# A change to a kernel

A Trainium2 kernel in raw Bass. Each change is traced through the code before it is run; then its result is given, and at the end why.

## The inputs

The reference program's inputs, by name, type and shape:

~~~text
x: float32 [100000, 64]
src: int32 [50000]
dst: int32 [50000]
edge_attr_32: float32 [50000, 32]
edge_type_16: int32 [50000]
L0_gnn_W: float32 [64, 64]
L0_gnn_b: float32 [64]
L1_gnn_We: float32 [32, 64]
L1_gnn_be: float32 [64]
L1_gnn_W1: float32 [64, 64]
L1_gnn_b1: float32 [64]
L1_gnn_W2: float32 [64, 64]
L1_gnn_b2: float32 [64]
L1_gnn_eps_gin: float32 []
L1_gnn_gamma: float32 [64]
L1_gnn_beta: float32 [64]
L2_gnn_W: float32 [64, 64]
L2_gnn_b: float32 [64]
L3_gnn_relation_weight: float32 [16, 64, 64]
L3_gnn_relation_embed: float32 [16, 64]
L3_gnn_W1: float32 [64, 64]
L3_gnn_W2: float32 [64, 64]
~~~

## The kernel

This version passes the check below. Parts that the changes do not touch are left out, as marked.

~~~python
import concourse.bass as bass
from concourse import mybir
from contextlib import ExitStack
P = 128
N, E, D, ED, R = 100000, 50000, 64, 32, 16
NI = 28
NBLK = 28
BLK = P * NI
NPAD = NBLK * BLK
J = 14
NG = 28
GE = P * J
EPAD = NG * GE
EF = EPAD // P
W = NI * D
GW = J * D
TABLE = NG * J
# ... lines 18 to 20 left out
MASKS = 2 * R + 1
QUARTERS = ((0, 512), (512, 512), (1024, 512), (1536, 256))
FRONT = 16
# ... lines 24 to 26 left out
MIN_NORM = 1e-15
MAX_NORM = 1.0 - 0.004
SLOTS = 4
# ... lines 30 to 32 left out
    def __init__(self, sem, bodies, unit=1):
        self.sem, self.bodies, self.unit, self.base = sem, bodies, unit, {}
        at = 0
        for phase, trips in PHASES:
# ... lines 37 to 39 left out
    def value(self, phase, k, n):
        return k * (self.bodies[phase] * self.unit) + (self.base[phase] + n) * self.unit
# ... lines 42 to 46 left out
        self.engine, self.sem, self.base, self.n, self.k, self.per = engine, sem, 0, 0, None, 0
# ... lines 48 to 61 left out
def gnn_kernel(nc, x, src, dst, eattr, etype, W0, b0, We, be, W1, b1, W2, b2, eps_gin, gamma, beta,
               WL2, bL2, RW, REmb, WA, WB, out):
    f32, i32 = mybir.dt.float32, mybir.dt.int32
    ALU, ACT, AX = mybir.AluOpType, mybir.ActivationFunctionType, mybir.AxisListType
    ctx = ExitStack()
    with ctx:
# ... lines 68 to 79 left out
        dst_d = dram("dst_d", [FRONT + EPAD + FRONT], i32)
        src_d = dram("src_d", [EPAD], i32)
        typ_d = dram("typ_d", [EPAD], i32)
        ea_d = dram("edge_attr_d", [EPAD, ED])
# ... lines 84 to 96 left out
        X = [sb(f"X{i}", [P, W]) for i in range(SLOTS)]
        A = [sb(f"A{i}", [P, W]) for i in range(SLOTS)]
        H = [sb(f"H{i}", [P, W]) for i in range(SLOTS)]
        C = [sb(f"C{i}", [P, W]) for i in range(2)]
        TT = sb("TT", [P, W])
        HT = sb("HT", [P, W])
        G = [sb(f"G{i}", [P, GW]) for i in range(SLOTS)]
        GB = [sb(f"GB{i}", [P, GW]) for i in range(2)]
        ix = [sb(f"ix{i}", [P, J], i32) for i in range(SLOTS)]
# ... lines 106 to 109 left out
        ST = sb("ST", [D, P + 1])
# ... lines 111 to 118 left out
        cont = sb("cont", [P, TABLE])
# ... lines 120 to 127 left out
        hmT = sb("hmT", [D, NG * P])
# ... lines 129 to 135 left out
        st = sb("st", [P, 12, NI])
        ident = sb("ident", [P, P])
        ones = sb("ones", [P, P])
        bd0, bd1, bd2, bdL2, bdA, bdB = (sb(n, [P, P]) for n in ("bd0", "bd1", "bd2", "bdL2", "bdA", "bdB"))
# ... lines 140 to 144 left out
        gam = sb("gam", [P, D])
        bet = sb("bet", [P, D])
# ... lines 147 to 151 left out
        zi = sb("zi", [1, EPAD - E], i32)
        negf = sb("negf", [1, FRONT])
        bounds = sb("bounds", [1, NG], i32)
        boundf = sb("boundf", [1, NG])
        evenf = sb("evenf", [1, NG])
# ... lines 157 to 163 stand in the diff
        ranks = H[0][:, 0:TABLE]
        cnts, sums0 = H[1][:, 0:NPAD // P], H[2][:, 0:NPAD // P]
        onesN = H[3][:, 0:NPAD // P]
# ... lines 167 to 172 stand in the diff
        NODE = ("node0", "node1", "node2", "node3")
        EDGE = ("edge0", "edge1", "edge2", "edge3")
        GATHER = ("edge0", "edge1", "edge2")
        def signal(name, bodies, unit=1):
            return Signal(sem(name), bodies, unit)
# ... lines 178 to 182 left out
        block_done = signal("block_done", {p: 4 for p in ("norm0",) + NODE})
        z_ready = signal("z_ready", {"node0": 4, "node1": 4, "node2": 4, "node3": 8})
# ... lines 185 to 189 left out
        op_full = signal("op_full", ROUNDS)
        u_full = signal("u_full", {"node0": 4, "node1": 4, "node2": 4, "node3": 8})
        LN = {"norm0": 4, "node0": 4, "node1": 8, "node2": 4}
        centered = signal("centered", {p: 2 * n for p, n in LN.items()})
        squared = signal("squared", {p: 2 * n for p, n in LN.items()})
# ... lines 195 to 203 stand in the diff
        ix_ready = signal("ix_ready", {**{p: 4 for p in GATHER}, "logits": 2})
        rows_ready = signal("rows_ready", {p: 4 for p in ("degree",) + EDGE})
        tails_ready = signal("tails_ready", {p: 4 for p in EDGE})
        tails_turned = signal("tails_turned", {p: 4 for p in EDGE})
        carry_ready = signal("carry_ready", {p: 4 for p in EDGE})
        carry_turned = signal("carry_turned", {p: 4 for p in EDGE})
# ... lines 210 to 250 left out
        sort_moved = sem("sort_moved")
# ... lines 252 to 259 left out
        def rotate(engine, parts, steps=None):
            trips = NG // 4
            low = min(lag for _, lag, _ in parts)
            high = max(lag for _, lag, _ in parts)
            def at(k, s, i):
                for part, lag, _ in parts:
                    if i is None:
                        back = (s - lag) // 4
                        part(k + back if back else k, (s - lag) % 4, None)
                    elif 0 <= i - lag < NG:
                        part((i - lag) // 4, (i - lag) % 4, i - lag)
            for i in range(min(low, 0), 4):
                at(None, None, i)
            with engine.Fori(1, trips - 1) as k:
                if steps:
                    steps.body(k - 1, 4 * sum(n for _, _, n in parts))
                for s in range(4):
                    at(k, s, None)
                if steps:
                    steps.body_end(trips - 2)
            for i in range(4 * (trips - 1), NG + max(high, 0)):
                at(None, None, i)
        def layer(engine, together, apart, steps=None):
# ... lines 283 to 293 left out
        def rows(t):
            return t[:, 0:W].rearrange("p (i d) -> p i d", d=D)
        def half_of(t, half):
            return t[:, half * W // 2:(half + 1) * W // 2]
        def spread(t, n, d=D):
            return t.unsqueeze(2).broadcast_to([P, n, d])
# ... lines 300 to 311 left out
        def _(sp):
            n = [0]
            def weight(to, frm):
                sp.dma_start(to, frm).then_inc(weights_in, 16)
# ... lines 316 to 318 left out
            def copy(to, frm):
                sp.dma_start(to, frm).then_inc(copied, 16)
# ... lines 321 to 334 left out
            sp.dma_start(ew[:, 0:EF].bitcast(i32), dst_r[FRONT:FRONT + EPAD].rearrange("(p i) -> p i", i=EF)).then_inc(given_in, 16)
            sp.dma_start(att[:, 0:EF].bitcast(i32), dst_r[FRONT - 1:FRONT - 1 + EPAD].rearrange("(p i) -> p i", i=EF)).then_inc(given_in, 16)
# ... lines 337 to 390 left out
            def load(phase, after=None):
                def part(k, s, i):
                    before = stored[s].value(phase, k, 0)
                    if i is None or i >= SLOTS:
                        sp.wait_ge(stored[s].sem, before)
                    if after and i != NBLK - 1:
                        late = (s + 1) % SLOTS
                        late_k = k if s + 1 < SLOTS else k + 1
                        sp.wait_ge(scattered[late].sem, scattered[late].value(after, late_k, J))
                    elif after:
                        sp.wait_ge(scattered[s].sem, scattered[s].value(after, k, J))
                    for buf, frm in FEED[phase]:
                        if i == NBLK - 1 and frm is x:
                            lo = (NBLK - 1) * BLK
                            sp.dma_start(buf[s][0:TAIL_P, :], x[lo:lo + TAIL_P * NI, :].rearrange("(p i) d -> p (i d)", i=NI)
                                         ).then_inc(loaded[s].sem, 16)
                            sp.dma_start(buf[s][TAIL_P:TAIL_P + 1, 0:TAIL_I * D],
                                         x[lo + TAIL_P * NI:N, :].rearrange("(p i) d -> p (i d)", i=TAIL_I)).then_inc(tail_io, 16)
                        else:
                            sp.dma_start(buf[s][:, :], node_rows(frm, k * 4 + s)).then_inc(loaded[s].sem, 16)
                return part
            def store(phase):
                def part(k, s, i):
                    sp.wait_ge(block_done.sem, block_done.value(phase, k, s + 1))
                    for buf, to in DRAIN[phase]:
                        if i == NBLK - 1 and to is out:
                            lo = (NBLK - 1) * BLK
                            sp.dma_start(out[lo:lo + TAIL_P * NI, :].rearrange("(p i) d -> p (i d)", i=NI), buf[s][0:TAIL_P, :]
                                         ).then_inc(stored[s].sem, 16)
                            sp.dma_start(out[lo + TAIL_P * NI:N, :].rearrange("(p i) d -> p (i d)", i=TAIL_I),
                                         buf[s][TAIL_P:TAIL_P + 1, 0:TAIL_I * D]).then_inc(tail_io, 16)
                        else:
                            sp.dma_start(node_rows(to, k * 4 + s), buf[s][:, :]).then_inc(stored[s].sem, 16)
                return part
            def attributes(k, s, i):
                if i is None or i >= 2:
                    back = (k, s - 2) if s >= 2 else (k - 1, s + 2)
                    sp.wait_ge(ea_turned.sem, ea_turned.value("edge1", back[0], back[1] + 1))
                sp.dma_start(EAb[s % 2], edge_view(ea_d, k * 4 + s, ED)).then_inc(ea_loaded[s % 2].sem, 16)
# ... lines 430 to 432 left out
                    sp.wait_ge(gb_used.sem, gb_used.value("edge3", back[0], back[1] + 1))
                sp.dma_start(GB[s % 2][:, :], edge_view(gs_d, k * 4 + s, D)).then_inc(ea_loaded[s % 2].sem, 16)
            def layer_io(n, extra):
                edge, node = f"edge{n}", f"node{n}"
# ... lines 437 to 444 left out
                for s in range(SLOTS):
                    sp.wait_ge(stored[s].sem, stored[s].end(node))
            rotate(sp, [(load("norm0"), 0, 0), (store("norm0"), 2, 0)])
            for s in range(SLOTS):
                sp.wait_ge(stored[s].sem, stored[s].end("norm0"))
# ... lines 450 to 452 left out
            def type_load(h, g):
                by_parity = typ_jp[bass.ds(g * J, J), :].rearrange("(i a) p -> a i p", a=2)
                for a in range(2):
                    sp.dma_start(X[h][a * D:(a + 1) * D, 0:GW].rearrange("q (i p) -> q i p", p=P),
                                 by_parity[a:a + 1].broadcast_to([D, J // 2, P])).then_inc(types_in[h].sem, 16)
            for h in range(2):
                type_load(h, h)
            def logits_body(k, last=False):
                for h in range(2):
                    sp.wait_ge(gathered[2 * h].sem, gathered[2 * h].value("logits", k, J))
                    sp.dma_start(edge_view(gs_d, k * 2 + h, D), G[2 * h][:, :]).then_inc(gs_stored[h].sem, 16)
# ... lines 464 to 474 left out
            sp.dma_start(m_d[FRONT:].rearrange("(p i) -> p i", i=EF), f2[:, :]).then_inc(flat_stored, 16)
            sp.wait_ge(flat_stored, 16 * 8)
            sp.dma_start(f3[:, :], m_d[FRONT - 1:FRONT - 1 + EPAD].rearrange("(p i) -> p i", i=EF)).then_inc(flat_in, 16)
            sp.dma_start(view3(dF), pgj(m_d, FRONT)).then_inc(flat_in, 16)
            sp.dma_start(view3(pF), pgj(m_d, FRONT - 1)).then_inc(flat_in, 16)
# ... lines 480 to 486 left out
            sp.dma_start(hmT[:, :], hm_d.rearrange("g p -> (g p)").unsqueeze(0).broadcast_to([D, NG * P])).then_inc(flat_in, 16)
# ... lines 488 to 492 left out
        def _(pool):
# ... lines 494 to 520 left out
            def scatter(phase, width=D, to=agg):
                def part(k, s, i):
                    hold(pool, rows_ready.sem, rows_ready.value(phase, k, s + 1))
                    for j in range(J):
                        pool.indirect_dma_start(to, bass.IndirectOffsetOnAxis(ap=wx[s][:, j:j + 1], axis=0),
                                                G[s][:, j * width:(j + 1) * width], None,
                                                bounds_check=N - 1, oob_is_err=False).then_inc(scattered[s].sem, 16)
                return part
            def fetch(phase, k, s, nth):
                hold(pool, ix_ready.sem, ix_ready.value(phase, k, nth))
# ... lines 531 to 534 left out
            def gather(phase):
                def part(k, s, i):
                    if i is None or i >= SLOTS:
                        hold(pool, scattered[s].sem, scattered[s].value(phase, k, 0))
                    fetch(phase, k, s, s + 1)
# ... lines 540 to 546 left out
            with pool.If(flag):
# ... lines 548 to 552 left out
                for to, frm in copies:
                    pool.dma_start(to, frm).then_inc(sort_moved, 16)
                pool.wait_ge(sort_moved, 16 * len(copies))
            with pool.Else():
                pool.dma_start(ea_r[0:E, :].rearrange("(a b) d -> a (b d)", a=400),
                               eattr.rearrange("(a b) d -> a (b d)", a=400)).then_inc(sort_load, 16)
                pool.dma_start(ea_r[E:, :].rearrange("(p a) d -> p (a d)", p=16),
                               A[0][0:16, 0:(EPAD - E) * ED // 16]).then_inc(sort_load, 16)
                pool.wait_ge(sort_load, 32)
                with pool.Fori(0, TABLE) as t:
                    here = dst_r[bass.ds(FRONT + t * P, P)]
                    pool.dma_start(dcol[:, :], here.unsqueeze(1)).then_inc(sort_load, 16)
                    pool.dma_start(drow[:, :], here.unsqueeze(0).broadcast_to([P, P])).then_inc(sort_load, 16)
# ... lines 566 to 569 left out
                    pool.indirect_dma_start(deg_d, bass.IndirectOffsetOnAxis(ap=cidx[:, 0:1], axis=0), newc[:, :], None,
                                            bounds_check=NPAD - 1, oob_is_err=False).then_inc(sort_new, 16)
# ... lines 572 to 574 left out
                pool.dma_start(tails_d[0:P].unsqueeze(1), col[:, 0:1]).then_inc(sort_row, 16)
                pool.wait_ge(sort_row, 16)
                pool.dma_start(row[0:1, 0:P], tails_d[0:P].unsqueeze(0)).then_inc(sort_row, 16)
                pool.wait_ge(sort_summed, 2)
                pool.dma_start(tails_d[P:2 * P].unsqueeze(0), row[0:1, P:2 * P]).then_inc(sort_row, 16)
                pool.wait_ge(sort_row, 48)
                pool.dma_start(col[:, 1:2], tails_d[P:2 * P].unsqueeze(1)).then_inc(sort_row, 16)
# ... lines 582 to 584 left out
                with pool.Fori(0, TABLE) as t:
                    pool.dma_start(dcol[:, :], dst_r[bass.ds(FRONT + t * P, P)].unsqueeze(1)).then_inc(sort_load, 16)
                    pool.dma_start(scol[:, :], src_r[bass.ds(t * P, P)].unsqueeze(1)).then_inc(sort_load, 16)
                    pool.dma_start(tcol[:, :], typ_r[bass.ds(t * P, P)].unsqueeze(1)).then_inc(sort_load, 16)
                    pool.dma_start(erow[:, :], ea_r[bass.ds(t * P, P), :]).then_inc(sort_load, 16)
                    hold(pool, sort_load, t * 64 + (32 + 32 * TABLE + 64))
# ... lines 591 to 601 stand in the diff
            pool.wait_ge(filled, 16 * NBLK)
            for edge, before in (("edge0", "norm0"), ("edge1", "node0"), ("edge2", "node1")):
                for s in range(SLOTS):
                    pool.wait_ge(stored[s].sem, stored[s].end(before))
                rotate(pool, [(gather(edge), 0, 0), (scatter(edge), 1, 0)])
            for s in range(SLOTS):
                pool.wait_ge(stored[s].sem, stored[s].end("node2"))
# ... lines 609 to 622 left out
        def _(pe):
# ... lines 624 to 630 left out
            def flat_turns(n):
                pe.wait_ge(turn_in, n)
                nc.tensor.transpose(TP[0][0:1, 0:P], col[:, 0:1], ident[:, :])
                nc.tensor.transpose(TP[0][0:1, P:2 * P], col[:, 1:2], ident[:, :]).then_inc(ready_tab, 1)
                pe.wait_ge(turn_in, n + 1)
                nc.tensor.transpose(TP[1][:, 0:1], row[0:1, 2 * P:3 * P], ident[0:1, 0:1]).then_inc(ready_tab, 1)
            flat_turns(2)
            pe.wait_ge(even_in, 1)
            def turn(src_tile, q):
                lo, width = QUARTERS[q]
# ... lines 641 to 643 left out
            def one_round(phase, k, r, src_tile, bd, brow):
                def product(q):
                    pe.wait_ge(tt_full.sem, tt_full.value(phase, k, 4 * r + q + 1))
                    lo, width = QUARTERS[q]
                    for c in range(0, width, P):
                        if brow is not None:
                            nc.tensor.matmul(OP[q][:, c:c + P], ones[0:1, :], brow[0:1, 0:P], start=True, stop=False)
                        ins = nc.tensor.matmul(OP[q][:, c:c + P], TT[:, lo + c:lo + c + P], bd[:, :],
                                               start=brow is None, stop=True)
                    ins.then_inc(op_full.sem, 1)
                for q in range(4):
                    turn(src_tile, q)
                    if q:
                        product(q - 1)
                product(3)
            def mlp_round(phase, k, r, src_tile):
                def hidden(q):
                    pe.wait_ge(tt_full.sem, tt_full.value(phase, k, 4 * r + q + 1))
                    lo, width = QUARTERS[q]
                    nc.tensor.matmul(MP[q % 2][:, 0:width], bd1[:, :], TT[:, lo:lo + width],
                                     start=True, stop=True).then_inc(mp_full.sem, 1)
                def product(q):
                    pe.wait_ge(ht_full.sem, ht_full.value(phase, k, 4 * r + q + 1))
                    lo, width = QUARTERS[q]
# ... lines 668 to 672 left out
                for q in range(4):
                    turn(src_tile, q)
                    if q:
                        hidden(q - 1)
                    if q > 1:
                        product(q - 2)
# ... lines 679 to 691 stand in the diff
                            one_round(phase, k, s, A[s], bd0, BR0)
                        elif phase == "node1":
                            mlp_round(phase, k, s, A[s])
                        else:
                            one_round(phase, k, s, A[s], bdL2, BRL2)
                return part
# ... lines 698 to 706 stand in the diff
                    pe.wait_ge(ea_loaded[s % 2].sem, ea_loaded[s % 2].value("edge1", k, s // 2 + 1))
                    if wait_rounds and (i is None or i >= 4):
                        back = (k, s - 3) if s >= 3 else (k - 1, s + 1)
                        pe.wait_ge(u_full.sem, u_full.value("node1", back[0], back[1] + 1))
                    for a in range(4):
                        w = min(P, J * ED - a * P)
                        ins = nc.tensor.transpose(OP[0][0:w, a * P:(a + 1) * P], EAb[s % 2][:, a * P:a * P + w], ident[:, :])
                    ins.then_inc(ea_turned.sem, 1)
                    pe.wait_ge(et_full.sem, et_full.value("edge1", k, s + 1))
                    for a in range(4):
                        w = min(P, J * ED - a * P)
                        to = MP[a // 2][:, (a % 2) * 256:(a % 2) * 256 + 2 * w]
                        nc.tensor.matmul(to, ones[0:1, :], BRE[0:1, 0:2 * w], start=True, stop=False)
                        ins = nc.tensor.matmul(to, ET[0:w, a * P:(a + 1) * P], bdE[0:w, 0:2 * w], start=False, stop=True)
                    ins.then_inc(ea_done.sem, 1)
# ... lines 722 to 732 stand in the diff
            pe_layer(2)
            with pe.Fori(0, NG // 2) as k:
                for h in range(2):
                    for turn_no, side in enumerate((1, 0)):
                        s = 2 * h + side
                        pe.wait_ge(gathered[s].sem, gathered[s].value("logits", k, J))
# ... lines 739 to 759 left out
            nc.tensor.transpose(MP[0][0:NG, 0:P], hmc[:, :], ident[:, :]).then_inc(ready_tab, 1)
            pe_layer(3)
        @block.scalar
        def _(act):
            act.wait_ge(consts, 1)
# ... lines 765 to 777 stand in the diff
                w = J * ED - 3 * P
                nc.scalar.activation(ET[0:w, 3 * P:4 * P], OP[0][0:w, 3 * P:4 * P], ACT.Copy).then_inc(et_full.sem, 1)
            def one_round(phase, k, r, to, order):
                base = 4 * r
                def turned(q):
                    lo, width = QUARTERS[q]
                    act.wait_ge(tp_full.sem, tp_full.value(phase, k, base + q + 1))
                    nc.scalar.activation(TT[:, lo:lo + width], TP[q % 2][:, 0:width], ACT.Copy).then_inc(tt_full.sem, 1)
                def hidden(q):
                    lo, width = QUARTERS[q]
# ... lines 788 to 790 left out
                def result(q):
                    lo, width = QUARTERS[q]
                    act.wait_ge(op_full.sem, op_full.value(phase, k, base + q + 1))
                    ins = nc.scalar.activation(to[:, lo:lo + width], OP[q][:, 0:width], ACT.Copy)
                    if q == 3:
                        ins.then_inc(u_full.sem, 1)
                        if phase == "node0":
                            act.wait_ge(u_full.sem, u_full.value(phase, k, r + 1))
                for item in order:
# ... lines 800 to 839 stand in the diff
                def apart():
                    if n == 1:
                        rotate(act, [(attributes, -1, 0)])
                    rotate(act, blocks(n, 0))
# ... lines 844 to 848 left out
            with act.Fori(0, NG // 2) as k:
                for h in range(2):
                    for turn_no, side in enumerate((1, 0)):
                        for q, (lo, width) in enumerate(HALVES):
                            act.wait_ge(tp_full.sem, tp_full.value("logits", k, 4 * h + 2 * turn_no + q + 1))
                            nc.scalar.activation(H[side][:, lo:lo + width], TP[q][:, 0:width], ACT.Copy).then_inc(tt_full.sem, 1)
# ... lines 855 to 868 left out
        def _(dve):
# ... lines 870 to 882 left out
            with dve.Else():
                sort = Steps(dve, sort_step)
# ... lines 885 to 913 left out
                sort(v.tensor_scalar(sums0[:, :], sums0[:, :], col[:, 1:2], None, ALU.add))
                dve.sem_inc(sort_summed, 1)
                with dve.Fori(0, TABLE) as t:
                    sort.body(t, 4)
                    dve.wait_ge(sort_old, t * 16 + 16 * (TABLE + 1))
# ... lines 919 to 925 stand in the diff
            def view3(t):
                return t[:, :].rearrange("p (g j) -> p g j", j=J)
            def edges(t, g):
                return t[:, bass.ds(g * J, J)]
# ... lines 930 to 987 left out
            step(v.reciprocal(dinv[:, :], dinv[:, :]))
            step(v.tensor_scalar_max(rdeg[:, :], rdeg[:, :], 1.0))
            step(v.reciprocal(rdeg[:, :], rdeg[:, :]))
            dve.wait_ge(weights_in, 16 * N_WEIGHTS)
# ... lines 992 to 1010 stand in the diff
                step(v.scalar_tensor_tensor(out=rows(H[s]), in0=rows(C[s % 2]), scalar=0.0, in1=spread(st[:, 0, :], NI),
                                            op0=ALU.max, op1=ALU.mult))
            def block_ready(phase, k, s, i):
                dve.wait_ge(loaded[s].sem, loaded[s].value(phase, k, LOADS[phase]))
                if i == NBLK - 1 and phase in TAIL_IO:
# ... lines 1016 to 1032 stand in the diff
                    if phase != "edge3":
                        dve.wait_ge(gathered[s].sem, gathered[s].value(phase, k, J))
                    else:
                        if i is None or i >= SLOTS:
# ... lines 1037 to 1041 left out
                    step(v.tensor_copy(wx[s][:, :], edges(widx, g)))
                    if phase == "edge1":
                        dve.wait_ge(ea_done.sem, ea_done.value(phase, k, s + 1))
# ... lines 1045 to 1070 stand in the diff
                    block_ready(phase, k, s, i)
                    if phase == "node0":
                        step(v.tensor_tensor(A[s][:, :], A[s][:, :], H[s][:, :], ALU.add))
                        step(v.tensor_tensor(rows(A[s]), rows(A[s]), spread(nodes(dinv, b), NI), ALU.mult))
                    elif phase == "node1":
                        step(v.scalar_tensor_tensor(out=A[s][:, :], in0=H[s][:, :], scalar=eps1[:, 0:1], in1=A[s][:, :],
                                                    op0=ALU.mult, op1=ALU.add))
                    elif phase == "node2":
                        step(v.tensor_tensor(rows(A[s]), rows(A[s]), spread(nodes(rdeg, b), NI), ALU.mult))
                    else:
                        step(v.tensor_tensor(C[s % 2][:, :], A[s][:, :], H[s][:, :], ALU.mult))
                        step(v.tensor_tensor(A[s][:, :], A[s][:, :], H[s][:, :], ALU.add))
                        dve.sem_inc(z_ready.sem, 1)
                    dve.sem_inc(z_ready.sem, 1)
                return part
# ... lines 1086 to 1151 stand in the diff
            dve_layer(2)
            def pair_indices(h, g):
                step(v.tensor_copy(ix[2 * h + 1][:, :], edges(dst_t, g)))
                step(v.tensor_copy(ix[2 * h][:, :], edges(src_t, g)))
# ... lines 1156 to 1158 left out
            def logits_body(k, last):
                for h in range(2):
                    dve.wait_ge(types_in[h].sem, types_in[h].value("logits", k, 2))
                    for turn_no, side in enumerate((1, 0)):
                        dve.wait_ge(tt_full.sem, tt_full.value("logits", k, 4 * h + 2 * turn_no + 2))
                        for r in range(R + side):
                            nth = h * MASKS + turn_no * (R + 1) + r + 1
                            if r >= 4:
                                dve.wait_ge(mask_used.sem, mask_used.value("logits", k, nth - 4))
                            elif turn_no and r == 0:
                                dve.wait_ge(mask_used.sem, mask_used.value("logits", k, nth - 1))
# ... lines 1170 to 1243 left out
~~~

## The check

Each version is built for the chip and then run in the instruction-level simulator with its race detector on. The run must end, and the outputs must be finite and agree with the reference within bounds. A version can fail by a data race, a semaphore race, a deadlock, NaN or inf, wrong values, a read of memory that it has not written, or a refusal by the build. The simulator fills memory that was never written with NaN and refuses most reads of bytes that still belong to an earlier tile.

## Change 1, to the kernel above

~~~diff
--- before.py
+++ after.py
@@ -157,7 +157,7 @@
         even = sb("even", [1, 1], i32)
         ok, okr = sb("ok", [P, 1]), sb("okr", [P, 1])
         in_order = sb("in_order", [1, 1], i32)
-        dcol, scol, tcol, cidx, pidx, pidx2 = (ix[0][:, i:i + 1] for i in range(6))
+        dcol, scol, tcol, cidx, pidx, pidx_front = (ix[0][:, i:i + 1] for i in range(6))
         drow, drowf, ahead = G[0][:, 0:P].bitcast(i32), G[1][:, 0:P], G[2][:, 0:P]
         dcolf, oldc, newc, same = (G[3][:, 8 * i:8 * i + w] for i, w in enumerate((1, 1, 1, 4)))
         erow = G[0][:, P:P + ED]
@@ -167,6 +167,7 @@
         TP = [ctx.enter_context(nc.psum_tensor(f"TP{i}", [P, 512], f32)) for i in range(2)]
         MP = [ctx.enter_context(nc.psum_tensor(f"MP{i}", [P, 512], f32)) for i in range(2)]
         OP = [ctx.enter_context(nc.psum_tensor(f"OP{i}", [P, 512], f32)) for i in range(4)]
+        TURNED_TAILS, TURNED_CARRY = OP[3][0:D, 256:256 + P], OP[3][:, 256 + P:256 + P + D]
         BR0, BR2, BRL2 = (brows[0:1, P * i:P * (i + 1)] for i in range(3))
         BRE = brows[0:1, 3 * P:]
         MASKED = [C[i // 2][:, (i % 2) * GW:(i % 2 + 1) * GW] for i in range(4)]
@@ -195,9 +196,8 @@
         var_ready = signal("var_ready", LN)
         std_ready = signal("std_ready", LN)
         usquared = signal("usquared", {"node0": 4})
+        unorm = signal("unorm", {"node0": 4})
         unorm2 = signal("unorm2", {"node0": 4})
-        unorm = signal("unorm", {"node0": 4})
-        uclamp = signal("uclamp", {"node0": 4})
         utanh = signal("utanh", {"node0": 4})
         gathered = [signal(f"gathered{i}", {**{p: J for p in GATHER}, "logits": J}, 16) for i in range(SLOTS)]
         scattered = [signal(f"scattered{i}", {p: J for p in ("degree",) + EDGE}, 16) for i in range(SLOTS)]
@@ -591,11 +591,11 @@
                     pool.indirect_dma_start(oldc[:, :], None, start_d, bass.IndirectOffsetOnAxis(ap=dcol[:, 0:1], axis=0)
                                             ).then_inc(sort_old, 16)
                     hold(pool, sort_placed, t + 1)
-                    for to, index, frm in ((dst_d.unsqueeze(1), pidx2, dcol), (src_d.unsqueeze(1), pidx, scol),
-                                           (typ_d.unsqueeze(1), pidx, tcol), (ea_d, pidx, erow)):
+                    for to, index, last, frm in ((dst_d.unsqueeze(1), pidx_front, FRONT + EPAD - 1, dcol),
+                                                 (src_d.unsqueeze(1), pidx, EPAD - 1, scol),
+                                                 (typ_d.unsqueeze(1), pidx, EPAD - 1, tcol), (ea_d, pidx, EPAD - 1, erow)):
                         pool.indirect_dma_start(to, bass.IndirectOffsetOnAxis(ap=index[:, 0:1], axis=0), frm[:, :], None,
-                                                bounds_check=FRONT + EPAD - 1 if to is not ea_d and index is pidx2 else EPAD - 1,
-                                                oob_is_err=False).then_inc(sort_moved, 16)
+                                                bounds_check=last, oob_is_err=False).then_inc(sort_moved, 16)
                     hold(pool, sort_moved, t * 64 + 64)
             pool.sem_inc(ordered, 1)
             rotate(pool, [(scatter("degree", 1, deg_d), 0, 0)])
@@ -679,13 +679,14 @@
                 hidden(3)
                 product(2)
                 product(3)
+            def second_round(k, s, i):
+                pe.wait_ge(z_ready.sem, z_ready.value("node3", k, 2 * s + 2))
+                one_round("node3", k, 2 * s + 1, C[s % 2], bdB, None)
             def rounds(phase):
                 def part(k, s, i):
                     if phase == "node3":
                         pe.wait_ge(z_ready.sem, z_ready.value(phase, k, 2 * s + 1))
                         one_round(phase, k, 2 * s, A[s], bdA, None)
-                        pe.wait_ge(z_ready.sem, z_ready.value(phase, k, 2 * s + 2))
-                        one_round(phase, k, 2 * s + 1, C[s % 2], bdB, None)
                     else:
                         pe.wait_ge(z_ready.sem, z_ready.value(phase, k, s + 1))
                         if phase == "node0":
@@ -698,9 +699,9 @@
             def carries(phase):
                 def part(k, s, i):
                     hold(pe, tails_ready.sem, tails_ready.value(phase, k, s + 1))
-                    nc.tensor.transpose(TP[0][0:D, 0:P], G[s][:, (J - 1) * D:J * D], ident[:, :]).then_inc(tails_turned.sem, 1)
+                    nc.tensor.transpose(TURNED_TAILS, G[s][:, (J - 1) * D:J * D], ident[:, :]).then_inc(tails_turned.sem, 1)
                     hold(pe, carry_ready.sem, carry_ready.value(phase, k, s + 1))
-                    nc.tensor.transpose(TP[1][:, 0:D], ST[:, 0:P], ident[0:D, 0:D]).then_inc(carry_turned.sem, 1)
+                    nc.tensor.transpose(TURNED_CARRY, ST[:, 0:P], ident[0:D, 0:D]).then_inc(carry_turned.sem, 1)
                 return part
             def attributes(wait_rounds):
                 def part(k, s, i):
@@ -722,11 +723,14 @@
                 return part
             def pe_layer(n):
                 edge, node = f"edge{n}", f"node{n}"
+                def second(lag):
+                    return [(second_round, lag, 0)] if n == 3 else []
                 def together():
-                    rotate(pe, [(carries(edge), 0, 0), (rounds(node), 2, 0)] + ([(attributes(True), -1, 0)] if n == 1 else []))
+                    rotate(pe, [(rounds(node), 2, 0), (carries(edge), 0, 0)] + second(2)
+                           + ([(attributes(True), -1, 0)] if n == 1 else []))
                 def apart():
                     rotate(pe, [(carries(edge), 0, 0)] + ([(attributes(False), -1, 0)] if n == 1 else []))
-                    rotate(pe, [(rounds(node), 0, 0)])
+                    rotate(pe, [(rounds(node), 0, 0)] + second(0))
                 layer(pe, together, apart)
             pe_layer(0)
             pe_layer(1)
@@ -765,13 +769,18 @@
             act.wait_ge(weights_in, 16 * N_WEIGHTS)
             act.wait_ge(sqrt_in, 1)
             nc.scalar.activation(dinv[:, :], dinv[:, :], ACT.Sqrt).then_inc(sqrt_out, 1)
-            def norm(phase, k, s, nth):
+            def squares(phase, k, s, nth):
                 for half in range(2):
                     act.wait_ge(centered.sem, centered.value(phase, k, 2 * nth + half - 1))
                     nc.scalar.activation(half_of(H[s], half), half_of(C[s % 2], half), ACT.Square).then_inc(squared.sem, 1)
+            def deviation(phase, k, s, nth):
                 act.wait_ge(var_ready.sem, var_ready.value(phase, k, nth))
                 nc.scalar.activation(st[:, 1, :], st[:, 0, :], ACT.Sqrt, scale=1.0 / D, bias=lneps[:, 0:1]).then_inc(std_ready.sem, 1)
-            rotate(act, [(lambda k, s, i: norm("norm0", k, s, s + 1), 0, 0)])
+            def squares_of(phase, nth=1, of=1):
+                return lambda k, s, i: squares(phase, k, s, of * s + nth)
+            def deviation_of(phase, nth=1, of=1):
+                return lambda k, s, i: deviation(phase, k, s, of * s + nth)
+            rotate(act, [(squares_of("norm0"), 0, 0), (deviation_of("norm0"), 0, 0)])
             def attributes(k, s, i):
                 act.wait_ge(ea_turned.sem, ea_turned.value("edge1", k, s + 1))
                 nc.scalar.activation(ET[:, 0:3 * P], OP[0][:, 0:3 * P], ACT.Copy)
@@ -800,40 +809,37 @@
                     {"t": turned, "h": hidden, "r": result}[item[0]](int(item[1]))
             MLP_ORDER = ("t0", "t1", "h0", "t2", "h1", "r0", "t3", "h2", "r1", "h3", "r2", "r3")
             ORDER = ("t0", "t1", "r0", "t2", "r1", "t3", "r2", "r3")
-            def lengths(k, s):
+            def lengths(k, s, i):
                 act.wait_ge(unorm2.sem, unorm2.value("node0", k, s + 1))
                 nc.scalar.activation(st[:, 3, :], st[:, 2, :], ACT.Sqrt).then_inc(unorm.sem, 1)
-                act.wait_ge(uclamp.sem, uclamp.value("node0", k, s + 1))
-                nc.scalar.activation(st[:, 5, :], st[:, 4, :], ACT.Tanh).then_inc(utanh.sem, 1)
+                act.wait_ge(unorm.sem, unorm.value("node0", k, s + 1))
+                nc.scalar.activation(st[:, 5, :], st[:, 3, :], ACT.Tanh).then_inc(utanh.sem, 1)
             def rounds(phase):
                 def part(k, s, i):
                     if phase == "node3":
                         one_round(phase, k, 2 * s, A[s], ORDER)
                         one_round(phase, k, 2 * s + 1, H[s], ORDER)
-                    elif phase == "node1":
-                        one_round(phase, k, s, A[s], MLP_ORDER[:5])
-                    elif phase == "node2":
-                        one_round(phase, k, s, A[s], ORDER[:5])
                     else:
-                        one_round(phase, k, s, A[s], ORDER)
+                        one_round(phase, k, s, A[s], (MLP_ORDER if phase == "node1" else ORDER)[:5])
+                return part
+            def rest(phase):
+                def part(k, s, i):
+                    one_round(phase, k, s, A[s], (MLP_ORDER if phase == "node1" else ORDER)[5:])
+                    if phase == "node0":
                         nc.scalar.activation(H[s][:, :], A[s][:, :], ACT.Square).then_inc(usquared.sem, 1)
                 return part
-            def rest(phase):
-                def part(k, s, i):
-                    one_round(phase, k, s, A[s], MLP_ORDER[5:] if phase == "node1" else ORDER[5:])
-                return part
-            def norms(phase, nth, of):
-                return lambda k, s, i: norm(phase, k, s, of * s + nth)
             def blocks(n, lag, extra=()):
+                node = f"node{n}"
+                if n == 3:
+                    return [(rounds(node), lag, 0)]
+                norms = 2 if n == 1 else 1
+                parts = [(rounds(node), lag, 0), (squares_of(node, 1, norms), lag + 1, 0), (rest(node), lag, 0),
+                         (deviation_of(node, 1, norms), lag + 1, 0)]
                 if n == 0:
-                    return [(rounds("node0"), lag, 0), (norms("node0", 1, 1), lag + 1, 0),
-                            (lambda k, s, i: lengths(k, s), lag, 0)]
+                    parts += [(lengths, lag, 0)]
                 if n == 1:
-                    return [(rounds("node1"), lag, 0), (norms("node1", 1, 2), lag + 1, 0), (rest("node1"), lag, 0),
-                            *extra, (norms("node1", 2, 2), lag + 1, 0)]
-                if n == 2:
-                    return [(rounds("node2"), lag, 0), (norms("node2", 1, 1), lag + 1, 0), (rest("node2"), lag, 0)]
-                return [(rounds("node3"), lag, 0)]
+                    parts += [*extra, (squares_of(node, 2, 2), lag + 1, 0), (deviation_of(node, 2, 2), lag + 1, 0)]
+                return parts
             def act_layer(n):
                 def together():
                     rotate(act, blocks(n, 2, [(attributes, -1, 0)]))
@@ -919,7 +925,7 @@
                     sort(v.tensor_tensor(same[:, 0:1], oldc[:, :], ranks[:, bass.ds(t, 1)], ALU.add))
                     sort(v.tensor_copy(pidx[:, :], same[:, 0:1]))
                     sort(v.tensor_scalar(same[:, 1:2], same[:, 0:1], float(FRONT), None, ALU.add))
-                    sort(v.tensor_copy(pidx2[:, :], same[:, 1:2]))
+                    sort(v.tensor_copy(pidx_front[:, :], same[:, 1:2]))
                     dve.sem_inc(sort_placed, 1)
                     sort.body_end(TABLE)
             dve.wait_ge(tables_in, 16 * 7)
@@ -992,19 +998,22 @@
             step(v.tensor_scalar_add(eps1[:, :], eps1[:, :], 1.0))
             def nodes(t, b):
                 return t[:, bass.ds(b * NI, NI)]
-            RSTD_STEPS = 6
-            def rstd(phase, k, s, nth, src_tile):
-                step(v.tensor_reduce(st[:, 0, :], rows(src_tile), AX.X, ALU.add))
+            def center(t, s):
+                step(v.tensor_reduce(st[:, 0, :], rows(t), AX.X, ALU.add))
                 for half in range(2):
                     lo, hi = half * NI // 2, (half + 1) * NI // 2
                     step(v.scalar_tensor_tensor(out=rows(C[s % 2])[:, lo:hi, :], in0=spread(st[:, 0, lo:hi], NI // 2), scalar=-1.0 / D,
-                                                in1=rows(src_tile)[:, lo:hi, :], op0=ALU.mult, op1=ALU.add))
+                                                in1=rows(t)[:, lo:hi, :], op0=ALU.mult, op1=ALU.add))
                     dve.sem_inc(centered.sem, 1)
+            CENTER_STEPS = 3
+            def variance(phase, k, s, nth):
                 for half in range(2):
                     lo, hi = half * NI // 2, (half + 1) * NI // 2
                     dve.wait_ge(squared.sem, squared.value(phase, k, 2 * nth + half - 1))
                     step(v.tensor_reduce(st[:, 0, lo:hi], rows(H[s])[:, lo:hi, :], AX.X, ALU.add))
                 dve.sem_inc(var_ready.sem, 1)
+            VARIANCE_STEPS = 2
+            def rstd(phase, k, s, nth):
                 dve.wait_ge(std_ready.sem, std_ready.value(phase, k, nth))
                 step(v.reciprocal(st[:, 0, :], st[:, 1, :]))
             def relu_scaled(s):
@@ -1016,17 +1025,19 @@
                     dve.wait_ge(tail_io, TAIL_IO[phase])
             def norm0(k, s, i):
                 block_ready("norm0", k, s, i)
-                rstd("norm0", k, s, s + 1, X[s])
+                center(X[s], s)
+                variance("norm0", k, s, s + 1)
+                rstd("norm0", k, s, s + 1)
                 step(v.tensor_tensor(st[:, 0, :], st[:, 0, :], nodes(dinv, k * 4 + s), ALU.mult))
                 relu_scaled(s)
                 dve.sem_inc(block_done.sem, 1)
-            rotate(dve, [(norm0, 0, RSTD_STEPS + 2)], step)
+            rotate(dve, [(norm0, 0, CENTER_STEPS + VARIANCE_STEPS + 3)], step)
             def indices(phase):
                 def part(k, s, i):
                     step(v.tensor_copy(ix[s][:, :], edges(src_t, k * 4 + s)))
                     dve.sem_inc(ix_ready.sem, 1)
                 return part
-            def sums(phase):
+            def messages(phase):
                 def part(k, s, i):
                     g = k * 4 + s
                     rows3 = G[s][:, :].rearrange("p (j d) -> p j d", d=D)
@@ -1045,26 +1056,36 @@
                         step(v.tensor_tensor(G[s][:, 0:512], G[s][:, 0:512], MP[0][:, :], ALU.add))
                         step(v.tensor_tensor(G[s][:, 512:GW], G[s][:, 512:GW], MP[1][:, 0:GW - 512], ALU.add))
                         step(v.tensor_scalar_max(G[s][:, :], G[s][:, :], 0.0))
+                return part
+            MESSAGE_STEPS = {"edge0": 1, "edge1": 4, "edge2": 1, "edge3": 2}
+            def chain(phase):
+                def part(k, s, i):
                     for j in range(1, J):
                         step(v.scalar_tensor_tensor(out=G[s][:, j * D:(j + 1) * D], in0=G[s][:, (j - 1) * D:j * D],
-                                                    scalar=cont[:, bass.ds(g * J + j, 1)], in1=G[s][:, j * D:(j + 1) * D],
+                                                    scalar=cont[:, bass.ds((k * 4 + s) * J + j, 1)], in1=G[s][:, j * D:(j + 1) * D],
                                                     op0=ALU.mult, op1=ALU.add))
                     dve.sem_inc(tails_ready.sem, 1)
                     step(v.tensor_copy(ST[:, 0:1], ST[:, P:P + 1]))
+                return part
+            CHAIN_STEPS = J
+            def carry(phase):
+                def part(k, s, i):
+                    g = k * 4 + s
+                    rows3 = G[s][:, :].rearrange("p (j d) -> p j d", d=D)
                     dve.wait_ge(tails_turned.sem, tails_turned.value(phase, k, s + 1))
-                    step(v.tensor_tensor_scan(ST[:, 1:P + 1], hmT[:, bass.ds(g * P, P)], TP[0][0:D, 0:P],
+                    step(v.tensor_tensor_scan(ST[:, 1:P + 1], hmT[:, bass.ds(g * P, P)], TURNED_TAILS,
                                               ST[:, 0:1], ALU.mult, ALU.add))
                     dve.sem_inc(carry_ready.sem, 1)
                     dve.wait_ge(carry_turned.sem, carry_turned.value(phase, k, s + 1))
                     carried = CR[:, :].rearrange("p (j d) -> p j d", d=D)
-                    step(v.tensor_tensor(carried, TP[1][:, 0:D].unsqueeze(1).broadcast_to([P, J, D]),
+                    step(v.tensor_tensor(carried, TURNED_CARRY.unsqueeze(1).broadcast_to([P, J, D]),
                                          spread(edges(hm, g), J), ALU.mult))
                     step(v.tensor_tensor(rows3, rows3, carried, ALU.add))
                     if phase == "edge3":
                         step(v.tensor_tensor(rows3, rows3, spread(edges(rden_t, g), J), ALU.mult))
                     dve.sem_inc(rows_ready.sem, 1)
                 return part
-            SUM_STEPS = {"edge0": 18, "edge1": 21, "edge2": 18, "edge3": 20}
+            CARRY_STEPS = {"edge0": 3, "edge1": 3, "edge2": 3, "edge3": 4}
             def project_in(phase):
                 def part(k, s, i):
                     b = k * 4 + s
@@ -1086,66 +1107,80 @@
             PROJECT_STEPS = {"node0": 2, "node1": 1, "node2": 1, "node3": 2}
             def leaky(t, slope):
                 step(v.scalar_tensor_tensor(out=t[:, :], in0=t[:, :], scalar=slope, in1=t[:, :], op0=ALU.mult, op1=ALU.max))
-            def finish(phase):
+            def take_in(phase):
                 def part(k, s, i):
                     if phase == "node0":
                         step(v.tensor_tensor(rows(A[s]), rows(A[s]), spread(st[:, 7, :], NI), ALU.mult))
                         step(v.tensor_tensor(X[s][:, :], X[s][:, :], A[s][:, :], ALU.add))
-                        rstd(phase, k, s, s + 1, X[s])
-                        relu_scaled(s)
+                        center(X[s], s)
                     elif phase == "node1":
                         dve.wait_ge(u_full.sem, u_full.value(phase, k, s + 1))
                         leaky(A[s], 0.2)
-                        rstd(phase, k, s, 2 * s + 1, A[s])
-                        step(v.tensor_tensor(rows(A[s]), rows(C[s % 2]), spread(st[:, 0, :], NI), ALU.mult))
-                        step(v.tensor_tensor(rows(A[s]), rows(A[s]), gam[:, :].unsqueeze(1).broadcast_to([P, NI, D]), ALU.mult))
-                        step(v.tensor_tensor(rows(A[s]), rows(A[s]), bet[:, :].unsqueeze(1).broadcast_to([P, NI, D]), ALU.add))
-                        step(v.tensor_tensor(X[s][:, :], X[s][:, :], A[s][:, :], ALU.add))
-                        rstd(phase, k, s, 2 * s + 2, X[s])
-                        relu_scaled(s)
+                        center(A[s], s)
                     elif phase == "node2":
                         dve.wait_ge(u_full.sem, u_full.value(phase, k, s + 1))
                         step(v.tensor_tensor(X[s][:, :], X[s][:, :], A[s][:, :], ALU.add))
-                        rstd(phase, k, s, s + 1, X[s])
-                        relu_scaled(s)
+                        center(X[s], s)
                     else:
                         dve.wait_ge(u_full.sem, u_full.value(phase, k, 2 * s + 2))
                         leaky(A[s], 0.01)
                         leaky(H[s], 0.01)
                         step(v.tensor_tensor(A[s][:, :], A[s][:, :], H[s][:, :], ALU.add))
                         step(v.tensor_tensor(X[s][:, :], X[s][:, :], A[s][:, :], ALU.add))
+                        dve.sem_inc(block_done.sem, 1)
+                return part
+            TAKE_STEPS = {"node0": 2 + CENTER_STEPS, "node1": 1 + CENTER_STEPS, "node2": 1 + CENTER_STEPS, "node3": 4}
+            def variances(phase, norms):
+                return lambda k, s, i: variance(phase, k, s, norms * s + 1)
+            def give_out(phase):
+                def part(k, s, i):
+                    if phase == "node1":
+                        rstd(phase, k, s, 2 * s + 1)
+                        step(v.tensor_tensor(rows(A[s]), rows(C[s % 2]), spread(st[:, 0, :], NI), ALU.mult))
+                        step(v.tensor_tensor(rows(A[s]), rows(A[s]), gam[:, :].unsqueeze(1).broadcast_to([P, NI, D]), ALU.mult))
+                        step(v.tensor_tensor(rows(A[s]), rows(A[s]), bet[:, :].unsqueeze(1).broadcast_to([P, NI, D]), ALU.add))
+                        step(v.tensor_tensor(X[s][:, :], X[s][:, :], A[s][:, :], ALU.add))
+                        center(X[s], s)
+                        variance(phase, k, s, 2 * s + 2)
+                        rstd(phase, k, s, 2 * s + 2)
+                    else:
+                        rstd(phase, k, s, s + 1)
+                    relu_scaled(s)
                     dve.sem_inc(block_done.sem, 1)
                 return part
-            FINISH_STEPS = {"node0": 3 + RSTD_STEPS, "node1": 6 + 2 * RSTD_STEPS, "node2": 2 + RSTD_STEPS, "node3": 4}
-            def factors(k, s, i):
+            GIVE_STEPS = {"node0": 2, "node1": 7 + CENTER_STEPS + VARIANCE_STEPS, "node2": 2}
+            def lengths(k, s, i):
                 dve.wait_ge(usquared.sem, usquared.value("node0", k, s + 1))
                 step(v.tensor_reduce(st[:, 2, :], rows(H[s]), AX.X, ALU.add))
+                step(v.tensor_scalar_max(st[:, 2, :], st[:, 2, :], MIN_NORM * MIN_NORM))
                 dve.sem_inc(unorm2.sem, 1)
-                dve.wait_ge(unorm.sem, unorm.value("node0", k, s + 1))
-                step(v.tensor_scalar_max(st[:, 4, :], st[:, 3, :], MIN_NORM))
-                dve.sem_inc(uclamp.sem, 1)
-                step(v.reciprocal(st[:, 6, :], st[:, 4, :]))
+            def factors(k, s, i):
                 dve.wait_ge(utanh.sem, utanh.value("node0", k, s + 1))
-                step(v.tensor_tensor(st[:, 7, :], st[:, 5, :], st[:, 6, :], ALU.mult))
-                step(v.tensor_tensor(st[:, 8, :], st[:, 7, :], st[:, 3, :], ALU.mult))
-                step(v.tensor_scalar_max(st[:, 8, :], st[:, 8, :], MIN_NORM))
-                step(v.reciprocal(st[:, 9, :], st[:, 8, :]))
-                step(v.tensor_scalar(st[:, 9, :], st[:, 9, :], MAX_NORM, 1.0, ALU.mult, ALU.min))
-                step(v.tensor_tensor(st[:, 7, :], st[:, 7, :], st[:, 9, :], ALU.mult))
-            FACTOR_STEPS = 9
+                step(v.reciprocal(st[:, 6, :], st[:, 3, :]))
+                step(v.scalar_tensor_tensor(out=st[:, 7, :], in0=st[:, 5, :], scalar=MAX_NORM, in1=st[:, 6, :],
+                                            op0=ALU.min, op1=ALU.mult))
             def dve_layer(n):
                 edge, node = f"edge{n}", f"node{n}"
                 step(v.memset(ST[:, :], 0.0))
                 look_ahead = [(indices(edge), -2, 1)] if n < 3 else []
-                groups = [(sums(edge), 0, SUM_STEPS[edge])]
-                def blocks(lag):
-                    return [(project_in(node), lag, PROJECT_STEPS[node]), (finish(node), lag + 1, FINISH_STEPS[node])] + (
-                        [(factors, lag, FACTOR_STEPS)] if n == 0 else [])
+                message_part = [(messages(edge), 0, MESSAGE_STEPS[edge])]
+                chain_part = [(chain(edge), 0, CHAIN_STEPS)]
+                carry_part = [(carry(edge), 0, CARRY_STEPS[edge])]
+                def project_part(lag):
+                    return [(project_in(node), lag, PROJECT_STEPS[node])] + ([(factors, lag + 1, 2)] if n == 0 else [])
+                def take_part(lag):
+                    return [(take_in(node), lag + 1, TAKE_STEPS[node])]
+                def variance_part(lag):
+                    return [(variances(node, 2 if n == 1 else 1), lag + 1, VARIANCE_STEPS)] if n < 3 else []
+                def give_part(lag):
+                    return ([(give_out(node), lag + 1, GIVE_STEPS[node])] if n < 3 else []) + (
+                        [(lengths, lag, 2)] if n == 0 else [])
                 def together():
-                    rotate(dve, look_ahead + groups + blocks(2), step)
+                    rotate(dve, look_ahead + message_part + project_part(2) + take_part(2) + chain_part
+                           + variance_part(2) + carry_part + give_part(2), step)
                 def apart():
-                    rotate(dve, look_ahead + groups, step)
-                    rotate(dve, blocks(0), step)
+                    rotate(dve, look_ahead + message_part + chain_part + carry_part, step)
+                    rotate(dve, project_part(0) + take_part(0) + variance_part(0) + give_part(0), step)
                 layer(dve, together, apart, step)
             dve_layer(0)
             dve_layer(1)
~~~

### Trace

1. Hunks in order.
- `pidx2` becomes `pidx_front`, the same column `ix[0][:, 5:6]`.
- `TURNED_TAILS` is `OP[3][0:64, 256:384]` and `TURNED_CARRY` is `OP[3][:, 384:448]`; both are in the bank of `OP[3]`.
- Semaphore `uclamp` is dropped, and `unorm` moves up one line.
- The Pool scatter takes its bound from the tuple.
- PE: `second_round` is split off, `carries` targets `OP[3]`, and `rounds` now precedes `carries`.
- ACT: `norm` is split into `squares` and `deviation`; `lengths` uses `st` rows 2, 3 and 5; node0 gets the `[:5]` and `rest` split.
- DVE: `rstd`, `sums` and `finish` are cut into parts with new step counts, and the factor maths is shortened.

2. Pool bounds. dst uses `FRONT + EPAD - 1` with `pidx_front`; src, typ and ea use `EPAD - 1`. The old conditional gave these same values. `pidx_front` is written by `v.tensor_copy(pidx_front[:, :], same[:, 1:2])` before `sort_placed`. This is equivalent.

3. DVE step counts.
- norm0: center 3, variance 2, reciprocal 1, multiply 1, `relu_scaled` 1, total 8; declared 3+2+3.
- edge0: 1+14+3=18, the old total. edge1: 4+14+3=21. edge3: 2+14+4=20. `chain` has 13 products and one copy, which is J.
- node1 give: 1+4+3+2+1+1=12; declared 7+5. node0 take: 2+3. node3 take: 2+1+1=4. `lengths` 2 and `factors` 2 match.
Every count agrees.

4. Factor maths. The old result is tanh(n)/n times min(MAX_NORM/tanh(n), 1). The new one is min(tanh(n), MAX_NORM)/n. The clamp sits on the square, 1e-30, which is a normal fp32 value, so st3 is about 1e-15 or more and its reciprocal is finite. The values agree to rounding.

5. Rows of `st`. At step i DVE runs `factors` for block i-3, which reads st3 and st5, and later `lengths` for i-2, which writes st2 and increments `unorm2`. ACT overwrites st3 and st5 only after that `unorm2`, so after the factor reads. ACT orders its own sqrt and tanh through `unorm`. DVE waits `utanh` before it reads or rewrites anything here. Row 0 passes from `center` to `variance` to `rstd` in DVE order, and neither `chain` nor `carry` touches it. C is filled by `center` for i-3 and consumed by `give_out` in the same step. These accesses are ordered.

6. Is there a wait cycle? Step i of node0, say i=8. DVE: messages 8, project 6, factors 5, take 5, chain 8, variance 5, carry 8, give 5, lengths 6. PE: rounds 6, carries 8. ACT: t0 t1 r0 t2 r1 of 6, squares 5, t3 r2 r3 of 6, usquared 6, deviation 5, lengths 6. `carry` 8 needs PE past product(3) of 6. That needs ACT t3, which needs squares 5, which needs `centered` 5, issued earlier by take 5. `deviation` 5 needs `var_ready`, issued before `carry`. `lengths` comes last on both sides. No cycle.
Node1: ACT `attributes` follows the first deviation and precedes the second squares; DVE reaches the second center after the first `std_ready`. PE `attributes` waits for `u_full` of the block just processed, which ACT's `rest` gives. No cycle.
Node3: `z_ready` 2s+2 comes from project, before chain, and take 5 needs the second round of 5, done one step earlier. No cycle.

7. H in node0. ACT `rest` squares A into H[s] for i-2; DVE `lengths` reads it; the next squares of that H waits for `centered` one step later. Ordered.

8. Now the bank of `OP[3]`. `QUARTERS[3]` is (1536, 256), so product(3) writes `OP[3][:, 0:256]`, and ACT reads it in `ins = nc.scalar.activation(to[:, lo:lo + width], OP[q][:, 0:width], ACT.Copy)`. Columns 256 to 447 are disjoint, and 448 is within 512. No byte is shared. A transpose there may clear written-bits of the bank, but each bias and product pair is issued together on PE, so no open accumulation is cut.

9. Disjoint columns do not settle the bank. The Trainium skill's PSUM page says that two different engines on one bank and quadrant at once collide even at disjoint columns, and that the guard must be by bank. What orders ACT's r3 of block i-2 before PE's transpose of group i? With i=8, PE issues product(3) of 6 and increments `op_full`. Its next part, `carries`, waits only on `tails_ready` 8 before its first transpose. DVE gives that after take 5 and chain 8; take 5 depends on `u_full` 5 or on factors 5, never on `u_full` 6. ACT still has r2 and r3 of 6 to run. If chain 8 has finished, PE writes `OP[3][0:64, 256:384]` while ACT reads `OP[3][:, 0:256]`, both in quadrants 0 and 1. Nothing printed orders them. The neighbouring `attributes` part does wait for `u_full` of that very block before it writes `OP[0]`; `carries` has no such wait.

10. Further pairs. DVE's scan reads `TURNED_TAILS` after `tails_turned`, again without ACT's r3 being known to be finished. In node3, `second_round` follows `carries` on PE; its product(3) writes `OP[3]` after `tt_full`, while DVE's read of `TURNED_CARRY` for group i has no signal back to PE. The next step's first round is safe, because project, which gives `z_ready`, follows `carry` on DVE. The earlier code used TP[0] and TP[1] with carries ahead of rounds, and DVE's read of them preceded the next `z_ready`.

11. Does the path run? `together` contains the overlap. `apart` runs carries alone and then rounds, which does not overlap within the layer. The body of `layer`, which selects between them, is left out, so which path the check's data takes cannot be read here. The detector's grain for disjoint columns of one bank is not visible either.

12. Weighing. Counts, maths, `st` reuse and wait order all close. The open place is the bank of `OP[3]`: PE write against ACT read in every joined layer, and PE write against DVE read in node3. If the joined path runs and banks are judged whole, the forecast is a PSUM bank conflict, met first in layer 0 once a node block and an edge group overlap. A pass remains possible if only bytes are compared.

Verdict before the run: it fails with a data race (chance of passing: 42 in 100).

### Result

The version failed with a data race.

~~~text
PsumBankConflict: PSUM bank conflict (core 0): Activation READ(OP3) and the earlier PE WRITE(OP3) both use PSUM bank 7, partitions 0-31, and nothing orders them: the earlier instruction is PE instruction #55 and engine Activation is only synchronized with PE instructions through #54.
Prior Instruction I-7035 :  PE Matmult out=[dt.float32@OP3_set+256:[[512, 64], [1, 128]]] in=[dt.float32@ident_set:[[128, 128], [1, 128]], dt.float32@G2_set+832:[[896, 128], [1, 64]]] start_tensor_calc=True stop_tensor_calc=True is_transpose=True tile_size=(128, 64) tile_position=(0, 0)  update:S[tails_turned]++1
Current Instruction I-14370 : ACT Activation wait:S[op_full]>=4 out=[dt.float32@A0_set+1536:[[1792, 128], [1, 256]]] in=[dt.float32@OP3_set:[[512, 128], [1, 256]], 0, 1, 0] func=ActivationFunctionType.Copy  update:S[u_full]++1
~~~

## Trying a fix

Step 9 found this: PE instruction #55 is the `tails_turned` transpose into `OP3`+256, and ACT's `op_full` wait reaches only #54. The turned tiles need banks already released by `tt_full`, `TP[0]` and `TP[1]`; step 10's `TURNED_CARRY` case in node3 also needs a `rows_ready` wait.

~~~diff
--- before.py
+++ after.py
@@ -168,5 +168,5 @@
         MP = [ctx.enter_context(nc.psum_tensor(f"MP{i}", [P, 512], f32)) for i in range(2)]
         OP = [ctx.enter_context(nc.psum_tensor(f"OP{i}", [P, 512], f32)) for i in range(4)]
-        TURNED_TAILS, TURNED_CARRY = OP[3][0:D, 256:256 + P], OP[3][:, 256 + P:256 + P + D]
+        TURNED_TAILS, TURNED_CARRY = TP[0][0:D, 0:P], TP[1][:, 0:D]
         BR0, BR2, BRL2 = (brows[0:1, P * i:P * (i + 1)] for i in range(3))
         BRE = brows[0:1, 3 * P:]
@@ -703,4 +703,6 @@
                     hold(pe, carry_ready.sem, carry_ready.value(phase, k, s + 1))
                     nc.tensor.transpose(TURNED_CARRY, ST[:, 0:P], ident[0:D, 0:D]).then_inc(carry_turned.sem, 1)
+                    if phase == "edge3":
+                        hold(pe, rows_ready.sem, rows_ready.value(phase, k, s + 1))
                 return part
             def attributes(wait_rounds):
~~~

The last `tt_full` wait of a round follows ACT's last read of `TP`, so `carries` may write there. DVE's reads precede the next block's `z_ready`; in edge3 the added wait covers `second_round`. DVE gives `rows_ready` needing nothing further from PE, so no cycle arises. PSUM size and step counts stay. The left-out `hold` and `layer`, and any second fault in the reordered parts, keep some doubt. Chance of passing: 80 in 100.

The patched version passed the check.

The run confirms that the moved tiles and the added wait pass together; the patched version was not run on a chip. The patch cures the reported pair: by the printed `product` and `hidden` lines, `carries` writes `TP` only after ACT's reads. The `rows_ready` wait was not tested alone. It gives up overlap of `second_round` with DVE's carry steps, including the multiply by `rden_t` that follows the last `TURNED_CARRY` read.

## Why change 1 failed

The deciding rule, from the message and the Trainium skill's PSUM page, is that engines conflict per bank and quadrant even at disjoint columns. By that page a chip would be harmed where the accesses overlap in time: error 1004 and mostly wrong read data (not run).

Before change 1, `carries` ran ahead of `rounds` and used `TP`. DVE's `sums` stood ahead of `project_in`, so the `z_ready` that opened a block's rounds followed the carry reads.

The trace in hindsight. The forecast was right. Step 9 decided it, and the reported case is its i=8 example at i=2. Step 11 left two doubts open, and the result settles both. The joined path was traced, since in `apart` all carries precede the rounds and `op_full` would cover them. The checker counts a whole bank despite disjoint columns. Step 12's "every joined layer" rests for node1 on the left-out body of `product`. Step 10's second fault, in node3, was not reported. The patched version leaves no `OP[3]` case of it, and orders the `TP[1]` case by the `rows_ready` wait.

To carry over. When a PSUM scratch region moves into spare columns of a bank in use, or its producer moves past another part, list every engine's accesses to the whole bank and the quadrants they touch. Then, for each pair from two different engines that shares a quadrant, find the wait that orders it, in both directions.
